# A change to a kernel

A Trainium2 kernel in raw Bass. Each change is traced through the code before it is run; then its result is given, and at the end why.

## The reference

~~~python
import numpy as np
import jax
import jax.numpy as jnp
def _softmax(x, axis=-1):
    return jax.nn.softmax(x, axis=axis)
def _gelu(x):
    return jax.nn.gelu(x, approximate=True)
def _silu(x):
    return jax.nn.silu(x)
def _sigmoid(x):
    return jax.nn.sigmoid(x)
def _layernorm(x, axis=-1, eps=1e-5):
    m = jnp.mean(x, axis=axis, keepdims=True)
    v = jnp.var(x, axis=axis, keepdims=True)
    return (x - m) / jnp.sqrt(v + eps)
def _scatter_add(tgt, idx, src, axis=0):
    return tgt.at[idx].add(src)
def _segment_sum(src, seg, n):
    return jax.ops.segment_sum(src, seg, n)
kernel_name = 'mk_adj_preln_d1_adj_256_915fe2'
def setup_inputs(seed: int = 0):
    np.random.seed(seed)
    _w = jnp.asarray
    def _rec_inputs():
        import jax
        import jax.numpy as jnp
        _gk = jax.random.key(seed)
        x = -0.0005207 + 1.001 * jax.random.normal(jax.random.fold_in(_gk, 1), (8192, 256), jnp.float32)
        _w = (1.0 + jnp.arange(8192, dtype=jnp.float32)) ** -0.5
        _w = _w / _w.mean()
        _pij = jnp.clip(0.00195312 * _w[:, None] * _w[None, :], 0.0, 1.0)
        _a = jax.random.uniform(jax.random.fold_in(_gk, 2), (8192, 8192)) < _pij
        adj = _a.astype(jnp.int32)
        return x, adj
    x, adj = _rec_inputs()
    def _L0_gnn_setup():
        import jax, jax.numpy as jnp
        import numpy as np
        N, D = (8192, 256)
        NEG_BIG = -9000000000000000.0
        key = jax.random.key(seed)
        k1, k2, k3 = jax.random.split(key, 3)
        h = jax.random.normal(k1, (N, D), dtype=jnp.float32)
        adj = jax.random.randint(k2, (N, N), 0, 2, dtype=jnp.int32)
        bound = np.sqrt(6.0 / (2 * D + 1)).astype(np.float32)
        a = jax.random.uniform(k3, (2 * D, 1), dtype=jnp.float32, minval=-bound, maxval=bound)
        return {'h': h, 'adj': adj, 'a': a}
    _L0_gnn_all = _L0_gnn_setup()
    _L0_gnn_in = {k: v for k, v in _L0_gnn_all.items() if k in ('a', )}
    del _L0_gnn_all
    return {
        "x": x,
        "adj": adj,
        "L0_gnn_a": _L0_gnn_in["a"],
    }
def reference(x, adj, L0_gnn_a):
    import jax
    import jax.numpy as jnp
    def _L0_gnn_ref(h, adj, a):
        import jax, jax.numpy as jnp
        import numpy as np
        N, D = (8192, 256)
        NEG_BIG = -9000000000000000.0
        d = h.shape[1]
        h1 = h @ a[:d]
        h2 = h @ a[d:]
        e = jax.nn.leaky_relu(h1 + h2.T, negative_slope=0.01)
        attention = jnp.where(adj > 0, e, NEG_BIG)
        attention = jax.nn.softmax(attention, axis=1)
        return attention @ h
    h = jnp.maximum(_layernorm(x, axis=-1), 0.0)
    x = x + _L0_gnn_ref(h, adj, L0_gnn_a)
    return x
_drawn_inputs = setup_inputs
def setup_inputs(seed=0):
    import zlib
    import numpy as np
    out = dict(_drawn_inputs(seed))
    spreads = {}
    factors = {}
    for name, (base, spread) in spreads.items():
        noise = np.random.default_rng([zlib.crc32(name.encode()), seed]).standard_normal(out[name].shape)
        drawn = base * np.exp(spread * noise) if base else spread * noise
        out[name] = jnp.asarray(drawn.astype(out[name].dtype))
    for name, factor in factors.items():
        out[name] = (out[name] * factor).astype(out[name].dtype)
    return out
~~~

## The kernel

This version passes the check below.

~~~python
import concourse.bass as bass
from concourse import mybir
from contextlib import ExitStack
from collections import namedtuple
Visit = namedtuple("Visit", "v n0 b c0 its prev pb f pa make phase made nxt head tail dt dt_next")
def masked_graph_attention(nc, x, adj, a, out):
    f32, f32r, i32, i8 = mybir.dt.float32, mybir.dt.float32r, mybir.dt.int32, mybir.dt.int8
    f8 = mybir.dt.float8e5
    ALU = mybir.AluOpType
    ACT = mybir.ActivationFunctionType
    ds = bass.ds
    P = 128
    N, D = x.shape
    G = 4
    BLK = P * G
    NB = N // BLK
    NT = N // P
    CI, PI = 2, 4
    NTOT = NB * NB // CI
    PAIR = 2 * BLK
    WC = D + 2
    HW = WC + 2
    HL, LL = 4, 2
    TAIL = 5
    TINY = 1e-37
    EPS = 1e-5
    SLOPE = 0.01
    HEADROOM = 35.0
    Q = NB // 4
    SH = NB // 2
    NPART = 3 * SH
    NFIN = 2 * SH
    WIDE = NB // CI
    MID, LATE = 1, 4
    N_MID = 2 * 6
    x_w = x.rearrange("(c p e) d -> c p e d", p=P, e=G)
    x_t = x.rearrange("(b t p) d -> b p t d", p=P, t=G)
    out_t = out.rearrange("(b t p) d -> b p t d", p=P, t=G)
    adj_turned = adj.rearrange("(b g r) j -> b r g j", r=32, g=4 * G)
    adj_v = adj.rearrange("(b t p) j -> b p t j", p=P, t=G)
    a_row = a.rearrange("k o -> o k")
    part = nc.dram_tensor("part_sums", (SH, P, G, WC), f32, kind="Internal").ap()
    r_dram = nc.dram_tensor("r_rows", (NB, BLK), f32, kind="Internal").ap()
    r_cols = r_dram.rearrange("c (p e) -> c p e", e=G)
    ctx = ExitStack()
    with ctx:
        def sb(name, shape, dt):
            return ctx.enter_context(nc.sbuf_tensor(name, shape, dt))
        def pb(name, shape, dt):
            return ctx.enter_context(nc.psum_tensor(name, shape, dt))
        def sem(name):
            return ctx.enter_context(nc.semaphore(name))
        h_hi = sb("h_hi", [P, NT, HW], f32r)
        h_lo = sb("h_lo", [P, NT, D], f32r)
        adj_in = sb("adj_in", [P, CI, G, BLK], i32)
        mask8 = sb("mask8", [P, CI, G, BLK], f8)
        x_last = adj_in[:, 0, 0:2, :].rearrange("p u j -> p (u j)").bitcast(f32).rearrange("p (e d) -> p e d", e=G)
        mask_words = mask8[:, :, :, :].rearrange("p c t j -> p (c t j)").bitcast(f32).rearrange(
            "p (c t w) -> p c t w", c=CI, t=G)
        W = sb("W", [P, 2, PAIR], f32)
        w_hi = sb("w_hi", [P, HL, PAIR], f32r)
        w_lo = sb("w_lo", [P, LL, PAIR], f32r)
        r_rep = sb("r_rep", [P, 2, BLK], f32)
        ident = sb("ident", [P, P], f32)
        one = sb("one", [P, 1], f32)
        ones = one[:, 0:1].to_broadcast([P, P])
        xb = sb("xb", [P, G, D], f32)
        xo = sb("xo", [P, G, WC], f32)
        hq = sb("hq", [P, G, D], f32)
        hb = sb("hb", [P, G, D], f32)
        stage = sb("stage", [P, G, WC], f32)
        hsum = sb("hsum", [P, D], f32)
        hmean, hshare = hb[:, 0, :], hb[:, 1, :]
        x_bufs = [xb[:, :, :], xo[:, :, 0:D]]
        x_ahead = W[:, 1, :].rearrange("p (e d) -> p e d", e=G)
        h_bufs = [hb[:, :, :], stage[:, :, 0:D]]
        prior = xo[:, :, :]
        r_all = sb("r_all", [P, NT], f32)
        g_all = sb("g_all", [P, NT], f32)
        q4 = sb("q4", [P, CI, G], f32)
        bst = sb("bst", [P, CI, G, 6], f32)
        mv = sb("mv", [P, CI, G, 2], f32)
        rstd = sb("rstd", [P, CI, G], f32)
        nmean = sb("nmean", [P, G], f32)
        shift = sb("shift", [P, CI, G], f32)
        zeros = sb("zeros", [P, G], f32)
        mhalf = sb("mhalf", [P, G], f32)
        h12 = sb("h12", [P, CI, 2, G], f32)
        anorm = sb("anorm", [P, 2], f32)
        nshift = sb("nshift", [P, 2], f32)
        nn = sb("nn", [P, 1], f32)
        fin = sb("fin", [P, 4, G], f32)
        dsum, zrow, den, rinv = fin[:, 0, :], fin[:, 1, :], fin[:, 2, :], fin[:, 3, :]
        eps = sb("eps", [P, G], f32)
        half = sb("half", [P, 2], f32)
        acc = pb("acc", [P, G, 512], f32)
        T = pb("T", [P, CI, BLK], f32)
        T8 = T[:, :, :].rearrange("p c w -> p (c w)").bitcast(i8).rearrange("p (c i e) -> p c e i", c=CI, e=G)
        a_ps = pb("a_ps", [P, 2 * D], f32)
        hs_ps = pb("hs_ps", [P, 512], f32)
        hs_acc = hs_ps[:, 0:D]
        r_first = acc[:, G - 1, :]
        s_a = sem("a_loaded")
        s_aps = sem("a_in_psum")
        s_adj = [sem(f"adj_loaded{i}") for i in range(CI)]
        s_x = [sem("x_even_loaded"), sem("x_odd_loaded")]
        s_xa = sem("x_ahead_loaded")
        s_xres = sem("x_rows_of_block_loaded")
        s_xlast = sem("x_of_last_block_loaded")
        s_tail = sem("last_block_step")
        s_rd = sem("r_stored")
        s_rr = sem("r_rep_loaded")
        s_r0 = sem("r_rep_first_ready")
        s_lay = sem("r_first_laid_out")
        s_const = sem("constants_ready")
        s_pool = sem("pool_step")
        s_mask = sem("mask_ready")
        s_gate = sem("convert_gate")
        s_pgate = sem("scale_gate")
        s_lgate = sem("load_gate")
        s_hq = sem("h_scaled")
        s_vgate = sem("aggregate_gate")
        s_T = sem("mask_transposed")
        s_turn = [sem(f"adj_turned_loaded{i}") for i in range(CI)]
        s_TV = sem("mask_transposed_by_vector")
        s_w = sem("w_ready")
        s_hi = sem("hi_ready")
        s_lo = sem("lo_ready")
        s_used = sem("pair_used")
        s_acc = sem("acc_done")
        s_free = sem("acc_evacuated")
        s_part = sem("part_stored")
        s_prior = sem("prior_part_loaded")
        s_add = sem("prior_part_added")
        s_den = sem("den_step")
        s_rinv = sem("rinv_ready")
        s_fin = sem("finish_step")
        s_y = sem("rows_normalised")
        s_o = sem("out_ready")
        s_out = sem("out_stored")
        s_bn = sem("bn_done")
        s_st = sem("stats_ready")
        s_rs = sem("rstd_ready")
        s_z = sem("normed_tiles")
        s_dot = sem("row_sums_done")
        s_ex = sem("exps_ready")
        s_hsum = sem("h_summed_by_tensor")
        s_hs = sem("h_summed_by_pool")
        s_hm = sem("h_total_ready")
        s_hh = sem("h_hi_ready")
        s_hl = sem("h_lo_ready")
        s_h0 = sem("first_h_hi_tiles")
        s_l0 = sem("first_h_lo_tiles")
        s_ns = sem("nshift_ready")
        s_mean = sem("h_mean_ready")
        block = ctx.enter_context(nc.Block())
        def run(eng, steps, h_made=None, h_summed=None):
            def visit(V):
                if V.its == 2:
                    steps(V, V.n0, V.c0, True, False, False)
                    steps(V, V.n0 + 1, V.c0 + CI, False, True, True)
                else:
                    steps(V, V.n0, V.c0, True, False, False)
                    steps(V, V.n0 + 1, V.c0 + CI, False, True, False)
                    with eng.Fori(2, V.its - 1) as it:
                        steps(V, V.n0 + it, V.c0 + it * CI, False, False, False)
                    steps(V, V.n0 + V.its - 1, V.c0 + (V.its - 1) * CI, False, False, True)
            def quarter(v, q, prev, make=None, phase=None, made=None, nxt=None, head=False, turn=False,
                        dt=MID, dt_next=MID):
                visit(Visit(v=v, n0=2 * v, b=v - SH * q, c0=Q * q, its=Q // CI, prev=prev,
                            pb=SH - 1 if turn else v - 1 - SH * q, f=None,
                            pa=v - SH - 1, make=make, phase=phase, made=made,
                            nxt=v + 1 - SH * q if nxt is None else nxt,
                            head=head, tail=False, dt=dt, dt_next=dt_next))
            def finals(m, prev):
                n0 = 2 * NPART + (2 + WIDE) * m
                visit(Visit(v=NPART + 2 * m, n0=n0, b=m, c0=NB - Q, its=Q // CI, prev=prev, pb=m + SH - 1, f=2 * m - 1,
                            pa=2 * SH - 1, make=None, phase=None, made=None, nxt=m + SH,
                            head=False, tail=False, dt=LATE, dt_next=LATE))
                tail = isinstance(m, int) and m == SH - 1
                visit(Visit(v=NPART + 2 * m + 1, n0=n0 + 2, b=m + SH, c0=0, its=WIDE, prev="rest", pb=m, f=2 * m,
                            pa=2 * SH + m, make=None, phase=None, made=None, nxt=None if tail else m + 1,
                            head=False, tail=tail, dt=LATE, dt_next=LATE))
            def two(j, q1, q2, prev1, prev2, nxt=None, dt=MID):
                quarter(5 + 2 * j, q1, prev1, make=SH + j, phase="early", made=SH - 1 + j, nxt=nxt, dt=dt)
                quarter(6 + 2 * j, q2, prev2, make=SH + j, phase="late", turn=q2 != q1)
            quarter(0, 0, None, head=True, dt=0, dt_next=0)
            quarter(1, 0, "first", make=Q, phase="whole", dt=0, dt_next=0)
            with eng.Fori(2, 5) as v:
                quarter(v, 0, "first", make=v + 3, phase="whole", made=v + 2, dt=0, dt_next=0)
            two(0, 0, 0, "first", "first", dt=0)
            two(1, 0, 1, "first", "first", nxt=0)
            with eng.Fori(2, 5) as j:
                two(j, 1, 1, "added", "added")
            two(5, 1, 2, "added", "added", nxt=0)
            with eng.Fori(6, 8) as j:
                two(j, 2, 2, "added", "added")
            quarter(21, 2, "added", made=NB - 1, dt_next=LATE)
            if h_made is not None:
                h_made()
            quarter(22, 2, "added", dt=LATE, dt_next=LATE)
            quarter(23, 2, "added", nxt=0, dt=LATE, dt_next=LATE)
            if h_summed is not None:
                h_summed()
            finals(0, "added")
            with eng.Fori(1, SH - 1) as m:
                finals(m, "full")
            finals(SH - 1, "full")
        @block.sync
        def _(sp):
            def load_x(c, parity, wait):
                if wait:
                    sp.wait_ge(s_z, G * (c - 1))
                sp.dma_start(x_bufs[parity], x_w[c]).then_inc(s_x[parity], 16)
            def load_more_x(c):
                sp.wait_ge(s_z, G * c)
                if isinstance(c, int) and c == Q:
                    sp.wait_ge(s_dot, 2 * G * Q + 2)
                sp.sem_inc(s_lgate, 1)
                sp.dma_start(x_bufs[0], x_w[c]).then_inc(s_x[0], 16)
            def load_adj(b, c, n, kc, wait, dt):
                if wait:
                    sp.wait_ge(s_mask, n * CI + kc - 1)
                    sp.sem_inc(s_lgate, 1)
                for q in range(4 if dt else 0):
                    sp.dma_start(adj_in[32 * q:32 * q + 32, kc, G - dt:G, :],
                                 adj_turned[b, :, 4 * (G - dt):4 * G, ds(c * BLK + q * P, P)]).then_inc(s_turn[kc], 16)
                if dt < G:
                    sp.dma_start(adj_in[:, kc, 0:G - dt, :], adj_v[b, :, 0:G - dt, ds(c * BLK, BLK)]
                                 ).then_inc(s_adj[kc], 16)
            def load_r(V):
                if V.head:
                    sp.wait_ge(s_aps, 1)
                    sp.wait_ge(s_dot, 2 * G * (Q - 1) + 2)
                    sp.wait_ge(s_rd, 16 * 2)
                else:
                    sp.wait_ge(s_rd, 16 * (V.nxt + 1))
                    sp.sem_inc(s_lgate, 1)
                    sp.wait_ge(s_w, PI * V.n0)
                    sp.sem_inc(s_lgate, 1)
                    sp.wait_ge(s_rr, 16 * V.v)
                sp.sem_inc(s_lgate, 1)
                sp.dma_start(r_rep[:, (V.v + 1) % 2, :], r_dram[ds(V.nxt, 1), :].partition_broadcast(P)).then_inc(
                    s_rr, 16)
            def steps(V, n, c, first, second, last):
                if V.head and first:
                    load_x(0, 0, False)
                    sp.dma_start(r_rep[:, 1, :], a_row.partition_broadcast(P)).then_inc(s_a, 16)
                    load_x(1, 1, False)
                for kc in range(CI):
                    if V.head and not first:
                        load_x(c + kc, kc, True)
                    if V.head and first and kc == 1:
                        sp.dma_start(x_ahead, x_w[2]).then_inc(s_xa, 16)
                    load_adj(V.b, c + kc, n, kc, not (V.head and first), V.dt)
                    if V.phase in ("early", "whole") and first and kc == 0:
                        load_more_x(V.make)
                    if V.nxt is not None and last and kc == (1 if V.head else 0):
                        load_r(V)
            run(sp, steps)
            sp.wait_ge(s_mask, NTOT * CI - 1)
            sp.dma_start(x_last, x_t[NB - 1]).then_inc(s_xlast, 16)
            for t in range(G):
                sp.wait_ge(s_tail, TAIL * (t + 1))
                sp.dma_start(out_t[NB - 1][:, t, :], x_last[:, t, :]).then_inc(s_out, 16)
            sp.wait_ge(s_out, 16 * (NFIN - 1 + G))
        @block.gpsimd
        def _(pool):
            nc.gpsimd.memset(ident[:], 0.0).then_inc(s_pool, 1)
            nc.gpsimd.memset(one[:], 1.0)
            nc.gpsimd.memset(mhalf[:], -0.5)
            nc.gpsimd.memset(half[:], 0.5)
            nc.gpsimd.memset(eps[:], EPS)
            nc.gpsimd.memset(zeros[:], 0.0)
            nc.gpsimd.memset(hsum[:], 0.0).then_inc(s_hs, 1)
            pool.wait_ge(s_pool, 1)
            nc.gpsimd.affine_select(out=ident[:], in_=ident[:], compare_op=ALU.not_equal, fill=1.0, base=0,
                                    pattern=[[-1, P]], channel_multiplier=1).then_inc(s_const, 1)
            pool.wait_ge(s_const, 1)
            def norm(c, parity):
                pool.wait_ge(s_st, c + 1)
                if not isinstance(c, int) or c > 1:
                    pool.wait_ge(s_z, G * (c - 1) if isinstance(c, int) and c < Q else G * c)
                nc.gpsimd.tensor_tensor(rstd[:, parity, :], mv[:, parity, :, 1], eps[:], ALU.add).then_inc(s_pool, 1)
                if not isinstance(c, int) or c > 0:
                    pool.wait_ge(s_rs, c)
                nc.gpsimd.tensor_tensor(nmean[:], zeros[:], mv[:, parity, :, 0], ALU.subtract)
                step = 2 if isinstance(c, int) and c == 0 else 2 * c + 4
                pool.wait_ge(s_pool, step)
                nc.gpsimd.tensor_tensor(rstd[:, parity, :], rstd[:, parity, :], mhalf[:], ALU.pow).then_inc(s_pool, 1)
                pool.wait_ge(s_pool, step + 1)
                nc.gpsimd.tensor_tensor(shift[:, parity, :], nmean[:], rstd[:, parity, :], ALU.mult).then_inc(s_rs, 1)
            def shift_of_exps():
                pool.wait_ge(s_dot, 2)
                nc.gpsimd.tensor_tensor(nshift[:], anorm[:], half[:], ALU.pow).then_inc(s_pool, 1)
                pool.wait_ge(s_pool, 4)
                nc.gpsimd.tensor_scalar(anorm[:], nshift[:], -float(D) ** 0.5, HEADROOM,
                                        ALU.mult, ALU.add).then_inc(s_pool, 1)
                pool.wait_ge(s_pool, 5)
                nc.gpsimd.tensor_scalar(nn[:], anorm[:, 0:1], anorm[:, 1:2], 0.0, ALU.min, ALU.min).then_inc(s_ns, 1)
            def first_rest_h():
                pool.wait_ge(s_hq, 1)
                pool.wait_ge(s_h0, 1)
                nc.gpsimd.tensor_tensor(h_hi[:, 0:G, D + 1:WC], q4[:, 0, :].rearrange("p (e o) -> p e o", o=1),
                                        h_hi[:, 0:G, D:D + 1].bitcast(f32), ALU.subtract)
                for e in range(G):
                    if e < G - 1:
                        pool.wait_ge(s_h0, e + 2)
                    else:
                        pool.wait_ge(s_hh, 1)
                    nc.gpsimd.tensor_tensor(h_lo[:, e:e + 1, 0:D], hq[:, e:e + 1, :], h_hi[:, e:e + 1, 0:D].bitcast(f32),
                                            ALU.subtract).then_inc(s_hl if e == G - 1 else s_l0, 1)
            def scale_h(c, parity):
                h = h_bufs[parity]
                pool.wait_ge(s_z, G * (c + 1))
                pool.wait_ge(s_ex, c + 1)
                if not isinstance(c, int) or c > 0:
                    pool.wait_ge(s_hl, c)
                pool.sem_inc(s_pgate, 1)
                for e in range(G):
                    last = nc.gpsimd.tensor_scalar(hq[:, e, :], h[:, e, :], q4[:, parity, e:e + 1], 1.0,
                                                   ALU.mult, ALU.mult)
                last.then_inc(s_hq, 1)
            def sum_rows(c):
                for e in range(G):
                    pool.wait_ge(s_hs, G * (c - Q) + e + 1)
                    nc.gpsimd.tensor_tensor(hsum[:], hsum[:], hb[:, e, :], ALU.add).then_inc(s_hs, 1)
            def rest_h(c, parity):
                pool.wait_ge(s_hh, c + 1)
                pool.wait_ge(s_hq, c + 1)
                tiles = ds(G * c, G)
                for e in range(G):
                    tile = ds(G * c + e, 1)
                    nc.gpsimd.tensor_tensor(h_lo[:, tile, 0:D], hq[:, e:e + 1, :], h_hi[:, tile, 0:D].bitcast(f32),
                                            ALU.subtract)
                nc.gpsimd.tensor_tensor(h_hi[:, tiles, D + 1:WC],
                                        q4[:, parity, :].rearrange("p (e o) -> p e o", o=1),
                                        h_hi[:, tiles, D:D + 1].bitcast(f32), ALU.subtract).then_inc(s_hl, 1)
            def add_prior(V):
                pool.wait_ge(s_prior, 16 * (V.pa + 1))
                pool.wait_ge(s_free, G * V.v)
                for t in range(G):
                    last = nc.gpsimd.tensor_tensor(stage[:, t, :], stage[:, t, :], prior[:, t, :], ALU.add)
                last.then_inc(s_add, 1)
            def finish(f, t):
                i = G * f + t
                if t == 0:
                    pool.wait_ge(s_xres, 16 * (f + 1))
                pool.wait_ge(s_y, i + 1)
                nc.gpsimd.tensor_tensor(xb[:, t, :], xb[:, t, :], stage[:, t, 0:D], ALU.add).then_inc(s_fin, 1)
                pool.wait_ge(s_fin, i + 1)
                nc.gpsimd.tensor_tensor(xb[:, t, :], xb[:, t, :], hshare, ALU.add).then_inc(s_o, 1)
            def steps(V, n, c, first, second, last):
                if V.head and first:
                    norm(0, 0)
                    shift_of_exps()
                    norm(1, 1)
                    scale_h(0, 0)
                    first_rest_h()
                    norm(2, 0)
                    scale_h(1, 1)
                    rest_h(1, 1)
                    norm(3, 1)
                if V.head and not first:
                    for m in (2, 3):
                        scale_h(m, m % CI)
                        rest_h(m, m % CI)
                if V.made is not None and first:
                    scale_h(V.made, 0)
                    sum_rows(V.made)
                if V.prev in ("added", "rest") and first:
                    add_prior(V)
                if V.phase in ("early", "whole") and first:
                    norm(V.make, 0)
                if V.made is not None and first:
                    rest_h(V.made, 0)
                if V.prev in ("full", "rest") and second:
                    for t in range(G):
                        finish(V.f, t)
            run(pool, steps)
        @block.scalar
        def _(act):
            def h_rows(c, parity, tiles):
                h = h_bufs[parity]
                xs = x_bufs[parity]
                if 0 in tiles:
                    act.wait_ge(s_rs, c + 1)
                    if isinstance(c, int) and c < Q:
                        if c == 2:
                            act.wait_ge(s_x[0], 32)
                        if c > 1:
                            act.wait_ge(s_hl, c - 1)
                            act.wait_ge(s_hsum, c - 1)
                    else:
                        act.wait_ge(s_hq, c)
                        act.wait_ge(s_hh, c)
                        if isinstance(c, int) and c == Q:
                            act.wait_ge(s_hsum, Q)
                        else:
                            act.wait_ge(s_hs, G * (c - Q) + 1)
                for e in tiles:
                    nc.scalar.activation(h[:, e, :], xs[:, e, :], ACT.Relu, bias=shift[:, parity, e:e + 1],
                                         scale=rstd[:, parity, e:e + 1]).then_inc(s_z, 1)
            def exps(c, parity):
                k = ds(G * c, G)
                act.wait_ge(s_dot, 2 * G * (c + 1) + 2)
                if isinstance(c, int) and c < Q:
                    if c == 0:
                        act.wait_ge(s_ns, 1)
                    if c > 1:
                        act.wait_ge(s_hl, c - 1)
                else:
                    act.wait_ge(s_hl, c)
                nc.scalar.activation(r_all[:, k], h12[:, parity, 0, :], ACT.Exp, bias=nn[:], scale=1.0 - SLOPE)
                nc.scalar.activation(g_all[:, k], h12[:, parity, 1, :], ACT.Exp, bias=nn[:], scale=SLOPE - 1.0)
                nc.scalar.activation(q4[:, parity, :], h12[:, parity, 1, :], ACT.Exp, bias=nn[:]).then_inc(s_ex, 1)
            def store_r(c):
                act.wait_ge(s_ex, c + 1)
                if not isinstance(c, int) or c > 0:
                    act.wait_ge(s_rd, 16 * c)
                act.dma_start(r_cols[c], r_all[:, ds(G * c, G)]).then_inc(s_rd, 16)
            def round_h(c, parity, tiles):
                h = h_bufs[parity]
                if 0 in tiles:
                    act.wait_ge(s_z, G * (c + 1))
                    act.wait_ge(s_ex, c + 1)
                for e in tiles:
                    nc.scalar.activation(h_hi[:, ds(G * c + e, 1), 0:D], h[:, e:e + 1, :], ACT.Copy,
                                         scale=q4[:, parity, e:e + 1])
                if G - 1 in tiles:
                    nc.scalar.activation(h_hi[:, ds(G * c, G), D:D + 1],
                                         q4[:, parity, :].rearrange("p (e o) -> p e o", o=1), ACT.Copy).then_inc(s_hh, 1)
            def first_round_h(tiles):
                if 0 in tiles:
                    act.wait_ge(s_z, G)
                    act.wait_ge(s_ex, 1)
                    nc.scalar.activation(h_hi[:, 0:G, D:D + 1], q4[:, 0, :].rearrange("p (e o) -> p e o", o=1),
                                         ACT.Copy).then_inc(s_h0, 1)
                for e in tiles:
                    nc.scalar.activation(h_hi[:, e:e + 1, 0:D], hb[:, e:e + 1, :], ACT.Copy,
                                         scale=q4[:, 0, e:e + 1]).then_inc(s_hh if e == G - 1 else s_h0, 1)
            def convert(n, kc, wait, dt):
                if dt < G:
                    act.wait_ge(s_adj[kc], 16 * (n + 1))
                if dt:
                    act.wait_ge(s_turn[kc], 64 * (n - N_MID + 1))
                if dt == G:
                    act.wait_ge(s_TV, (n - N_MID) * CI + kc - 1)
                elif wait:
                    act.wait_ge(s_T, n * CI + kc - 1)
                act.sem_inc(s_gate, 1)
                nc.scalar.activation(mask8[:, kc, :, :].rearrange("p t j -> p (t j)"),
                                     adj_in[:, kc, :, :].rearrange("p t j -> p (t j)"),
                                     ACT.Sign, bias=mhalf[:, 0:1], scale=1.0, saturate=False).then_inc(s_mask, 1)
            def round_w(g, k, wait):
                act.wait_ge(s_w, g + 1)
                if wait:
                    act.wait_ge(s_used, g + 1 - HL)
                nc.scalar.activation(w_hi[:, k % HL, :], W[:, k % 2, :], ACT.Relu).then_inc(s_hi, 1)
            def evacuate(V):
                if V.prev in ("first", "added"):
                    if isinstance(V.v, int) and V.v == 1:
                        act.wait_ge(s_hl, Q)
                        act.wait_ge(s_hsum, Q)
                    else:
                        act.wait_ge(s_part, 16 * (V.v - 1))
                elif isinstance(V.f, int) and V.f == 0:
                    act.wait_ge(s_part, 16 * NPART)
                else:
                    act.wait_ge(s_o, G * V.f)
                for t in range(G):
                    if t < G - 1:
                        act.wait_ge(s_acc, (G - 1) * (V.v - 1) + t + 1)
                    else:
                        act.wait_ge(s_used, PI * V.n0)
                    nc.scalar.activation(stage[:, t, :], acc[:, t, 0:WC], ACT.Copy).then_inc(s_free, 1)
            def store_part(V):
                if V.prev == "first":
                    act.wait_ge(s_free, G * V.v)
                    act.dma_start(part[V.pb], stage[:, :, :]).then_inc(s_part, 16)
                else:
                    act.wait_ge(s_add, V.pa + 1)
                    act.dma_start(part[V.pb], stage[:, :, :]).then_inc(s_part, 16)
            def load_prior(V):
                if isinstance(V.pa, int) and V.pa == 0:
                    act.wait_ge(s_z, G * Q)
                else:
                    act.wait_ge(s_add, V.pa)
                act.wait_ge(s_part, 16 * (V.pa + 1))
                act.dma_start(prior, part[V.pb]).then_inc(s_prior, 16)
            def load_x_again(V):
                if isinstance(V.f, int) and V.f == 0:
                    act.wait_ge(s_z, G * NB)
                else:
                    act.wait_ge(s_out, 16 * V.f)
                act.dma_start(xb[:, :, :], x_t[V.pb]).then_inc(s_xres, 16)
            def normalise(f, t):
                i = G * f + t
                if t == 0:
                    act.wait_ge(s_rinv, f + 1)
                if not isinstance(f, int) or i > 0:
                    act.wait_ge(s_o, i)
                nc.scalar.activation(stage[:, t, 0:D], stage[:, t, 0:D], ACT.Copy, scale=rinv[:, t:t + 1])
                nc.scalar.activation(hshare, hmean, ACT.Copy, scale=zrow[:, t:t + 1]).then_inc(s_y, 1)
            def store_out(V):
                act.wait_ge(s_o, G * (V.f + 1))
                act.dma_start(out_t[V.pb], xb[:, :, :]).then_inc(s_out, 16)
            def begin():
                act.wait_ge(s_a, 16)
                nc.scalar.activation(a_ps[:, :], r_rep[:, 1, :], ACT.Copy).then_inc(s_aps, 1)
                act.wait_ge(s_const, 1)
                h_rows(0, 0, range(G))
                convert(0, 0, False, 0)
                exps(0, 0)
                h_rows(1, 1, [0, 1])
                act.wait_ge(s_lay, 1)
                nc.scalar.activation(r_rep[:, 0, :], r_first, ACT.Copy).then_inc(s_r0, 1)
                first_round_h([0, 1])
            def head_chunk(m):
                round_w(2 * m, 2 * m % PI, 2 * m >= HL)
                if m == 0:
                    first_round_h([2, 3])
                    store_r(0)
                if m + 1 < Q:
                    h_rows(m + 1, (m + 1) % CI, [2, 3])
                convert((m + 1) // CI, (m + 1) % CI, m > 0, 0)
                round_w(2 * m + 1, (2 * m + 1) % PI, 2 * m + 1 >= HL)
                if m + 1 < Q:
                    exps(m + 1, (m + 1) % CI)
                    if m + 2 < Q:
                        h_rows(m + 2, m % CI, [0, 1])
                    round_h(m + 1, (m + 1) % CI, range(G))
                    store_r(m + 1)
            def side_work(V, k):
                if V.made is not None:
                    if k == 0:
                        round_h(V.made, 0, [0, 1])
                    if k == 2:
                        round_h(V.made, 0, [2, 3])
                        store_r(V.made)
                if V.prev is not None:
                    if k == 1:
                        evacuate(V)
                if V.phase == "whole":
                    if k == 3:
                        h_rows(V.make, 0, [0, 1])
                    if k == 4:
                        h_rows(V.make, 0, [2, 3])
                if V.phase == "early":
                    if k == 6:
                        h_rows(V.make, 0, [0, 1])
                    if k == 7:
                        h_rows(V.make, 0, [2, 3])
                if V.phase in ("whole", "late") and k == 7:
                    exps(V.make, 0)
                if V.prev in ("first", "added") and k == 4:
                    store_part(V)
                if V.prev in ("added", "rest") and k == 0:
                    load_prior(V)
                if V.prev in ("full", "rest") and k == 2:
                    load_x_again(V)
                if V.prev == "full":
                    if 3 <= k < 3 + G:
                        normalise(V.f, k - 3)
                    if k == 7:
                        store_out(V)
                if V.prev == "rest":
                    if 4 <= k < 4 + G:
                        normalise(V.f, k - 4)
                    if k == 2 * PI:
                        store_out(V)
            def steps(V, n, c, first, second, last):
                if V.head and first:
                    begin()
                if V.head:
                    for m in (c, c + 1):
                        head_chunk(m)
                    return
                for k in range(PI):
                    kc = k // 2
                    if k % 2 == 0 and not (V.tail and last and kc == 1):
                        convert(n + (kc + 1) // CI, (kc + 1) % CI, True, V.dt_next if last and kc == 1 else V.dt)
                    round_w(n * PI + k, k, True)
                    if first:
                        side_work(V, k)
                    if second:
                        side_work(V, PI + k)
                    if last and V.prev == "rest":
                        side_work(V, 2 * PI + k)
            def mean():
                act.wait_ge(s_hm, 1)
                act.wait_ge(s_hl, NB)
                nc.scalar.activation(hmean, hs_acc, ACT.Copy, scale=1.0 / N).then_inc(s_mean, 1)
            run(act, steps, h_summed=mean)
        @block.vector
        def _(dve):
            def stats(c, parity, loaded, tiles):
                ahead = isinstance(c, int) and c == 2
                xs = x_ahead if ahead else x_bufs[parity]
                if 0 in tiles:
                    if ahead:
                        dve.wait_ge(s_xa, 16)
                    else:
                        dve.wait_ge(s_x[parity], 16 * loaded)
                    if not isinstance(c, int) or c > 1:
                        dve.wait_ge(s_rs, c - 1 if isinstance(c, int) and c < Q else c)
                for e in tiles:
                    last = nc.vector.bn_stats(bst[:, parity, e, :], xs[:, e, :])
                if G - 1 in tiles:
                    last.then_inc(s_bn, 1)
                    dve.wait_ge(s_bn, c + 1)
                    dve.sem_inc(s_vgate, 1)
                    for e in range(G):
                        last = nc.vector.bn_aggr(mv[:, parity, e, :], bst[:, parity, e, :])
                    last.then_inc(s_st, 1)
            def scores(c, parity, tiles):
                h = h_bufs[parity]
                early = isinstance(c, int) and c < Q
                out = [xo[:, 0, 0:D], xo[:, 1, 0:D]]
                if early:
                    out = [xb[:, 0, :], xb[:, 1, :]] if c == Q - 1 else [r_rep[:, 1, 0:D], r_rep[:, 1, D:2 * D]]
                if 0 in tiles:
                    if early:
                        if c > 1:
                            dve.wait_ge(s_ex, c - 1)
                    else:
                        dve.wait_ge(s_ex, c)
                for e in tiles:
                    dve.wait_ge(s_z, G * c + e + 1)
                    for j in range(2):
                        dve.wait_ge(s_dot, 2 * G * c + 2 * e + j + 1)
                        nc.vector.scalar_tensor_tensor(out[j], h[:, e, :], 1.0, a_ps[:, j * D:(j + 1) * D],
                                                       ALU.mult, ALU.mult, accum_out=h12[:, parity, j, e:e + 1]
                                                       ).then_inc(s_dot, 1)
            def transpose_mask(V, n, kc):
                g = n * CI + kc
                t = G - V.dt
                if V.dt < G:
                    dve.wait_ge(s_T, g + 1)
                else:
                    dve.wait_ge(s_mask, g + 1)
                dve.sem_inc(s_vgate, 1)
                nc.vector.transpose(T[:, kc, t * P:], mask_words[:, kc, t:G, :]).then_inc(s_TV, 1)
            def weights(V, c, c_tot, g, k, wait):
                if V.dt < G:
                    dve.wait_ge(s_T, c_tot + 1)
                if V.dt:
                    dve.wait_ge(s_TV, c_tot - CI * N_MID + 1)
                if wait:
                    dve.wait_ge(s_lo, g - 1)
                for u in range(2):
                    e = 2 * (k % 2) + u
                    last = nc.vector.scalar_tensor_tensor(W[:, k % 2, u * BLK:(u + 1) * BLK], r_rep[:, V.v % 2, :],
                                                          g_all[:, ds(G * c + e, 1)], T8[:, k // 2, e, :],
                                                          ALU.max, ALU.mult)
                last.then_inc(s_w, 1)
            def subtract(g, k, wait):
                dve.wait_ge(s_hi, g + 1)
                if wait:
                    dve.wait_ge(s_used, g + 1 - LL)
                nc.vector.scalar_tensor_tensor(w_lo[:, k % LL, :], W[:, k % 2, :], 0.0, w_hi[:, k % HL, :].bitcast(f32),
                                               ALU.max, ALU.subtract).then_inc(s_lo, 1)
            def denominators(V):
                if V.prev == "rest":
                    dve.wait_ge(s_add, V.pa + 1)
                else:
                    dve.wait_ge(s_free, G * V.v)
                f = V.f
                if not isinstance(f, int) or f > 0:
                    dve.wait_ge(s_y, G * f)
                nc.vector.tensor_tensor(dsum[:], stage[:, :, D], stage[:, :, D + 1], ALU.add).then_inc(s_den, 1)
                dve.wait_ge(s_den, 3 * f + 1)
                nc.vector.tensor_scalar(zrow[:], dsum[:], 0.0, None, ALU.is_equal).then_inc(s_den, 1)
                dve.wait_ge(s_den, 3 * f + 2)
                nc.vector.tensor_tensor(den[:], zrow[:], dsum[:], ALU.add).then_inc(s_den, 1)
                dve.wait_ge(s_den, 3 * f + 3)
                nc.vector.reciprocal(rinv[:], den[:]).then_inc(s_rinv, 1)
            stats(0, 0, 1, range(G))
            dve.wait_ge(s_a, 16)
            for j in range(2):
                nc.vector.scalar_tensor_tensor(stage[:, j, 0:D], r_rep[:, 1, j * D:(j + 1) * D], 1.0,
                                               r_rep[:, 1, j * D:(j + 1) * D], ALU.mult, ALU.mult,
                                               accum_out=anorm[:, j:j + 1]).then_inc(s_dot, 1)
            stats(1, 1, 1, range(G))
            dve.wait_ge(s_aps, 1)
            scores(0, 0, range(G))
            stats(2, 0, 2, range(G))
            dve.wait_ge(s_r0, 1)
            def side_work(V, k):
                if V.phase == "whole":
                    if k == 1:
                        stats(V.make, 0, V.make - 1, [0, 1])
                    if k == 2:
                        stats(V.make, 0, V.make - 1, [2, 3])
                    if k >= 4:
                        scores(V.make, 0, [k - 4])
                if V.phase == "early" and 1 <= k <= 4:
                    stats(V.make, 0, V.make - 1, [k - 1])
                if V.phase == "late" and k >= 4:
                    if k == 4 and V.prev == "added":
                        dve.wait_ge(s_add, V.pa + 1)
                    scores(V.make, 0, [k - 4])
                if (V.prev, k) in (("full", 3), ("rest", 4)):
                    denominators(V)
            def steps(V, n, c, first, second, last):
                if first and not V.head:
                    dve.wait_ge(s_rr, 16 * V.v)
                for k in range(PI):
                    kc = k // 2
                    g = n * PI + k
                    if V.head:
                        m = c + kc if V.head else None
                        dve.wait_ge(s_ex, m + 1)
                        weights(V, m, n * CI + kc, g, k, not (first and k < 2))
                        if m + 1 < Q:
                            scores(m + 1, (kc + 1) % CI, [0, 1] if k % 2 == 0 else [2, 3])
                        if g == 2:
                            stats(3, 1, 2, range(G))
                        subtract(g, k, not (first and k < LL))
                    else:
                        if V.dt and k % 2 == 0:
                            transpose_mask(V, n, kc)
                        if not (isinstance(V.v, int) and V.v == 1 and first and k < 2):
                            subtract(g - 2, (k + 2) % 4, True)
                        if first:
                            side_work(V, k)
                        if second:
                            side_work(V, PI + k)
                        weights(V, c + kc, n * CI + kc, g, k, True)
            run(dve, steps)
            for k in range(2, 4):
                subtract(NTOT * PI - 4 + k, k, True)
            dve.wait_ge(s_xlast, 16)
            dve.wait_ge(s_mean, 1)
            dve.wait_ge(s_y, G * (NFIN - 1))
            for t in range(G):
                if t < G - 1:
                    dve.wait_ge(s_acc, (G - 1) * (NPART + NFIN - 1) + t + 1)
                else:
                    dve.wait_ge(s_used, NTOT * PI)
                col = slice(t, t + 1)
                d_hi, d_lo = acc[:, t, D:D + 1], acc[:, t, D + 1:WC]
                nc.vector.tensor_scalar(zrow[:, col], d_hi, d_lo, 0.0, ALU.add, ALU.is_equal).then_inc(s_tail, 1)
                nc.vector.tensor_scalar(den[:, col], d_hi, d_lo, TINY, ALU.add, ALU.max).then_inc(s_tail, 1)
                dve.wait_ge(s_tail, TAIL * t + 1)
                nc.vector.scalar_tensor_tensor(x_last[:, t, :], hmean, zrow[:, col], x_last[:, t, :],
                                               ALU.mult, ALU.add).then_inc(s_tail, 1)
                dve.wait_ge(s_tail, TAIL * t + 2)
                nc.vector.reciprocal(rinv[:, col], den[:, col]).then_inc(s_tail, 1)
                dve.wait_ge(s_tail, TAIL * t + 4)
                nc.vector.scalar_tensor_tensor(x_last[:, t, :], acc[:, t, 0:D], rinv[:, col], x_last[:, t, :],
                                               ALU.mult, ALU.add).then_inc(s_tail, 1)
        @block.tensor
        def _(pe):
            pe.wait_ge(s_const, 1)
            def transpose_mask(n, kc, wait, dt):
                g = n * CI + kc
                if dt == G:
                    return
                pe.wait_ge(s_mask, g + 1)
                if wait:
                    pe.wait_ge(s_w, 2 * (g - 1))
                for t in range(G - dt):
                    last = nc.tensor.transpose(T[:, kc, t * P:(t + 1) * P], mask_words[:, kc, t, :], ident[:])
                last.then_inc(s_T, 1)
            def lay_out_first_r():
                pe.wait_ge(s_ex, 1)
                cells = r_first.rearrange("p (q e) -> p e q", e=G)
                for e in range(G):
                    last = nc.tensor.transpose(cells[:, e, :], r_all[:, e:e + 1].to_broadcast([P, P]), ident[:])
                last.then_inc(s_lay, 1)
            def sum_h(c, parity):
                h = h_bufs[parity]
                pe.wait_ge(s_z, G * (c + 1))
                for e in range(G):
                    last = nc.tensor.matmul(hs_acc, ones, h[:, e, :], start=c == 0 and e == 0,
                                            stop=False, skip_group_check=True)
                last.then_inc(s_hsum, 1)
            def add_row_sums():
                pe.wait_ge(s_hs, G * (NB - Q) + 1)
                nc.tensor.matmul(hs_acc, ones, hsum[:], start=False, stop=True,
                                 skip_group_check=True).then_inc(s_hm, 1)
            def row_tile(c, k, t, start, stop):
                for u in range(2):
                    tile = G * c + 2 * (k % 2) + u
                    cols = slice(u * BLK + t * P, u * BLK + (t + 1) * P)
                    rhs_hi = h_hi[:, ds(tile, 1), 0:WC].rearrange("p o w -> p (o w)")
                    rhs_lo = h_lo[:, ds(tile, 1), :].rearrange("p o w -> p (o w)")
                    nc.tensor.matmul(acc[:, t, 0:WC], w_hi[:, k % HL, cols], rhs_hi,
                                     start=start and u == 0, stop=False)
                    nc.tensor.matmul(acc[:, t, 0:D], w_hi[:, k % HL, cols], rhs_lo, start=False, stop=False)
                    last = nc.tensor.matmul(acc[:, t, 0:WC], w_lo[:, k % LL, cols], rhs_hi,
                                            start=False, stop=stop and u == 1)
                return last
            def products(V, c, g, k, start, stop):
                pe.wait_ge(s_hi, g + 1)
                pe.wait_ge(s_lo, g + 1)
                for t in range(G):
                    if start and not V.head:
                        pe.wait_ge(s_free, G * (V.v - 1) + t + 1)
                    last = row_tile(c, k, t, start, stop)
                    if stop and t < G - 1:
                        last.then_inc(s_acc, 1)
                last.then_inc(s_used, 1)
            def last_products(c, g, k):
                pe.wait_ge(s_hi, g + 1)
                pe.wait_ge(s_lo, g + 1)
                for t in range(2):
                    row_tile(c, k, t, False, False)
                pe.wait_ge(s_hi, g + 2)
                pe.wait_ge(s_lo, g + 2)
                for t in range(2):
                    row_tile(c, k + 1, t, False, True).then_inc(s_acc, 1)
                row_tile(c, k, 2, False, False)
                row_tile(c, k + 1, 2, False, True).then_inc(s_acc, 1)
                row_tile(c, k, 3, False, False).then_inc(s_used, 1)
                row_tile(c, k + 1, 3, False, True).then_inc(s_used, 1)
            def steps(V, n, c, first, second, last):
                if V.head and first:
                    transpose_mask(0, 0, False, 0)
                    lay_out_first_r()
                    sum_h(0, 0)
                if first and not V.head and V.its == 2:
                    pe.wait_ge(s_hl, V.c0 + Q)
                for k in range(PI):
                    kc = k // 2
                    m = c + kc if V.head else None
                    if V.head and m == 0 and k == 0:
                        pe.wait_ge(s_l0, 2)
                    elif V.head:
                        pe.wait_ge(s_hl, m + 1)
                    if V.tail and last and kc == 1:
                        if k == 2:
                            last_products(c + kc, n * PI + k, k)
                        continue
                    products(V, c + kc, n * PI + k, k, first and k == 0, last and k == PI - 1)
                    if k % 2 == 0 and V.head:
                        transpose_mask((m + 1) // CI, (m + 1) % CI, m > 0, 0)
                    elif k % 2 == 0 and not (V.tail and last):
                        transpose_mask(n + 1, kc, True, V.dt_next if last else V.dt)
                    if V.head and k % 2 == 1 and m + 1 < Q:
                        sum_h(m + 1, (m + 1) % CI)
                    if V.head and k % 2 == 1 and m + 1 == Q:
                        transpose_mask(n + 1, 1, True, 0)
            run(pe, steps, h_made=add_row_sums)
_INS = ['x', 'adj', 'L0_gnn_a']
def kernel(**inputs):
    import numpy as _np
    import concourse.bacc as _bacc
    from concourse import mybir as _mybir
    from concourse.bass_utils import run_bass_kernel_spmd as _run
    nc = _bacc.Bacc("TRN2", target_bir_lowering=False, num_devices=1)
    arrays, args = {}, []
    for name in _INS:
        v = _np.ascontiguousarray(inputs[name])
        arrays[f"in_{name}_dram"] = v
        args.append(nc.dram_tensor(f"in_{name}_dram", v.shape, _mybir.dt.from_np(v.dtype), kind="ExternalInput").ap())
    shape = inputs["x"].shape
    args.append(nc.dram_tensor("out_dram", shape, _mybir.dt.from_np(_np.dtype("float32")), kind="ExternalOutput").ap())
    masked_graph_attention(nc, *args)
    r = _run(nc, [arrays], core_ids=[0])
    return r.results[0]["out_dram"]
~~~

## The check

Each version is built for the chip and then run in the instruction-level simulator with its race detector on. The run must end, and the outputs must be finite and agree with the reference within bounds. A version can fail by a data race, a semaphore race, a deadlock, NaN or inf, wrong values, a read of memory that it has not written, or a refusal by the build. The simulator fills memory that was never written with NaN and refuses most reads of bytes that still belong to an earlier tile.

## Change 1, to the kernel above

~~~diff
--- before.py
+++ after.py
@@ -31,7 +31,7 @@
     NPART = 3 * SH
     NFIN = 2 * SH
     WIDE = NB // CI
-    MID, LATE = 1, 4
+    MID, LATE = 1, 2
     N_MID = 2 * 6
     x_w = x.rearrange("(c p e) d -> c p e d", p=P, e=G)
     x_t = x.rearrange("(b t p) d -> b p t d", p=P, t=G)
@@ -125,6 +125,7 @@
         s_TV = sem("mask_transposed_by_vector")
         s_w = sem("w_ready")
         s_hi = sem("hi_ready")
+        s_lo0 = sem("lo_first_half_ready")
         s_lo = sem("lo_ready")
         s_used = sem("pair_used")
         s_acc = sem("acc_done")
@@ -646,10 +647,10 @@
                     dve.wait_ge(s_T, c_tot + 1)
                 if V.dt:
                     dve.wait_ge(s_TV, c_tot - CI * N_MID + 1)
-                if wait:
-                    dve.wait_ge(s_lo, g - 1)
                 for u in range(2):
                     e = 2 * (k % 2) + u
+                    if wait:
+                        dve.wait_ge(s_lo if u else s_lo0, g - 1)
                     last = nc.vector.scalar_tensor_tensor(W[:, k % 2, u * BLK:(u + 1) * BLK], r_rep[:, V.v % 2, :],
                                                           g_all[:, ds(G * c + e, 1)], T8[:, k // 2, e, :],
                                                           ALU.max, ALU.mult)
@@ -658,8 +659,11 @@
                 dve.wait_ge(s_hi, g + 1)
                 if wait:
                     dve.wait_ge(s_used, g + 1 - LL)
-                nc.vector.scalar_tensor_tensor(w_lo[:, k % LL, :], W[:, k % 2, :], 0.0, w_hi[:, k % HL, :].bitcast(f32),
-                                               ALU.max, ALU.subtract).then_inc(s_lo, 1)
+                for u in range(2):
+                    half_pair = slice(u * BLK, (u + 1) * BLK)
+                    nc.vector.scalar_tensor_tensor(w_lo[:, k % LL, half_pair], W[:, k % 2, half_pair], 0.0,
+                                                   w_hi[:, k % HL, half_pair].bitcast(f32),
+                                                   ALU.max, ALU.subtract).then_inc(s_lo if u else s_lo0, 1)
             def denominators(V):
                 if V.prev == "rest":
                     dve.wait_ge(s_add, V.pa + 1)
~~~

### Trace

1. Hunks in order.
   - `LATE` goes from 4 to 2. This touches `load_adj`, `convert`, both `transpose_mask` functions and `weights`, on `adj_in`, `mask8`, `T`, `s_adj`, `s_turn`, `s_T` and `s_TV`.
   - A semaphore `s_lo0` is added.
   - `weights` waits per half: u=0 on `s_lo0`, u=1 on `s_lo`, both at `g - 1`.
   - `subtract` becomes two instructions of 512 columns, which increment `s_lo0` and then `s_lo`.

2. Constants: NB=16, Q=4, SH=8, NTOT=128, NPART=24, NFIN=16, WIDE=8, N_MID=12. Visits 0 to 5 (n 0 to 11) have dt 0. Visits 6 to 21 (n 12 to 43) have dt 1. Visits 22, 23 and all finals (n 44 to 127) had dt 4 and now have 2.

3. Do the two loads cover `adj_in[:, kc]` once? At dt=2 the turned loads write `[32q:32q+32, kc, 2:4, :]`, 32x1024 elements, from groups 8:16 times 128 columns, also 32x1024. The plain load writes `[:, kc, 0:2, :]`. The destinations are disjoint. Groups 8 to 15 of 32 rows are rows 256 to 511 of the block, exactly t=2 and 3. The layout is complete.

4. Do the load counts meet the waits? `convert` with dt<G waits `s_adj[kc] >= 16 * (n + 1)`. The old late phase never incremented `s_adj`, so a stale count would hang. Now `if dt < G` loads at every n: n=44 waits 720, after 45 loads, and n=127 waits 2048, after 128. `s_turn` rises 64 per n from n=12: n=44 waits 64*33=2112, and n=127 waits 7424. The next load into a slot waits `s_mask >= n*CI+kc-1`, the conversion of chunk g-2, which itself waited for both earlier totals. Two generations of DMA therefore never share a count in flight. Counts agree.

5. Does `mask8` get overwritten while VectorE reads it? At dt=2, `convert` waits only `s_T >= g-1`, which covers TensorE's half of chunk g-2. VectorE reads `mask_words[:, kc, 2:4, :]` of that chunk. Take chunk 91, converted at n=45, k=0. ScalarE has just run `round_w(179)`, which waits `s_w >= 180`. Pair 179 belongs to chunk 89, and VectorE's `weights` waits `s_TV >= 89-24+1` before writing it. The transpose of chunk 89 is thus complete. Chunk 92 at k=2 follows `round_w(181)`, pair 181 of chunk 90, likewise. At the head of finals the same sequence holds, since pairs are numbered continuously.

6. PSUM bank `T[:, kc]`, 512 fp32, is one bank. TensorE writes columns 0:256 and VectorE writes 256:512. The Trainium skill (PSUM) makes same bank and quadrant a collision even at disjoint columns. VectorE waits `s_T >= g+1` because dt<G, so TensorE's transposes of chunk g are done. TensorE's next write to that bank, for g+2, waits `s_w >= 2(g+1)`, which includes both pairs of chunk g read through `T8`. With g=91: wait 92 first, then 184. Meanwhile TensorE may write only the other bank. No collision.

7. Chunk values: VectorE's transpose takes `mask_words[:, kc, 2:4, :]`, 2x128 words, into 256 columns. Block q, group g gives `T[32q+w, 32g+r]`, column j=128q+4w+e=4p+e, matching the `e` view of `T8` and TensorE's part, where partition is word index p. Shapes are legal, whole 32x32 blocks with 4-byte words.

8. Can the late phase deadlock now that TensorE transposes? At the end of a visit, n0-1, k=2, TensorE needs chunk 2n0+1 converted. ScalarE does this at n0, k=0, before `round_w(4*n0)` and before `evacuate` at k=1. That conversion needs `s_T >= 2n0`, chunk 2n0-1, transposed by TensorE one n earlier. VectorE's transpose of chunk 2n0 needs a TensorE transpose issued at n0-1, k=0, before any `s_free` wait. TensorE's own `s_w >= 2(g-1)` for g=2n0+1 is 4n0, satisfied by pair 4n0-1, whose `weights` needs only `subtract(4n0-3)` and chunk 2n0-1. `subtract(4n0-3)` waits `s_used >= 4n0-4`, pairs up to 4n0-5, already passed. `normalise` waits on `s_rinv`, produced by `denominators` at VectorE k=3 or 4, after `s_free` or `s_add`; neither needs a later chunk. The chain is acyclic.

9. Tail, n=127: TensorE skips transposes (`V.tail and last`), and chunks 254 and 255 were transposed at n=126. ScalarE converts 255 at k=0. `x_last` overlays `adj_in[:, 0, 0:2]`, loaded after `s_mask >= 255`, so chunk 254 was read. The plain load that now fills those bytes was awaited by that conversion. Closed.

10. The `dt_next` handover at visit 21 to 22: TensorE at n=43 transposes chunks 88 and 89 with dt 2, ScalarE converts 88 with `dt_next` 2 and 89 with visit 22's dt 2, and the loads for n=44 use dt 2. All agree.

11. The split subtract. `weights` for g overwrites `W[:, k%2]`, last read by `subtract(g-2)` and `round_w(g-2)`. u=0 waits `s_lo0 >= g-1`, the completion of half 0 of `subtract(g-2)`. The u=1 subtract may still run, but reads columns 512:1024 only. `round_w(g-2)` read both halves, and `subtract(g-2)` waited `s_hi >= g-1` earlier on this queue. Trips: g=0,1 no wait; g=2 waits 1, after `subtract(0)`; g=511 waits 510, after `subtract(509)`. Every call issues one increment of each.

12. TensorE waits only on `s_lo`; does that cover half 0 of `w_lo`? Both halves are VectorE instructions in order, and the Trainium skill (TensorE) calls that queue strict FIFO. The caveat about early starts concerns reading a predecessor's output; here neither half reads the other's. The u=1 instruction, same size and issued later, carries `s_lo`, like `last.then_inc(s_w, 1)` in `weights`. WAR on `w_lo[k%LL]` closes by the `s_used >= g+1-LL` wait ahead of both halves. `w_hi` reuse follows `s_used`, which follows `s_lo`.

13. Builder matters: operands keep dtypes, `half_pair` shadows nothing, one semaphore is added. The nested loop of finals gains dynamic waits and a plain load. Register pressure there is not determinable from the lines, a modest residual risk.

14. Forecast: no fault was found. The riskiest access is the early overwrite of `W` half 0 while the other half's subtract runs, closed by `dve.wait_ge(s_lo if u else s_lo0, g - 1)`. Next is the shared bank of `T`, closed by `dve.wait_ge(s_T, g + 1)` and `pe.wait_ge(s_w, 2 * (g - 1))`. A pass is expected.

Verdict before the run: it passes the check (chance of passing: 88 in 100).

### Result

The version passed the check. It also gave the right result on a Trainium2 chip.

## Why change 1 passed

A near version failed with a data race:

~~~text
RaceCondition: Single-core race (core 0)
WRITE(W) without proper synchronization with prior op READ(W) which is DVE instruction #90, but this WRITE is only synchronized with DVE instructions through #89.
Prior Instruction I-5521 : DVE TensorScalarPtr wait:S[pair_used]>=6 out=[dt.float32r@w_lo_set+1024:[[2048, 128], [1, 1024]]] in=[dt.float32@W_set+1024:[[2048, 128], [1, 1024]], 0, dt.float32@w_hi_set+3072:[[4096, 128], [1, 1024]]] op0=AluOpType.max reverse0=False op1=AluOpType.subtract reverse1=False apply_transpose=False is_tensor_scalar_addr=False is_scalar_tensor_tensor=True is_tensor_tensor_scan=False negate_second_output=False  update:S[lo_ready]++1
[cut]
~~~

From that version to this one:

~~~diff
--- before.py
+++ after.py
@@ -32,5 +32,5 @@
     NFIN = 2 * SH
     WIDE = NB // CI
-    MID, LATE = 1, 4
+    MID, LATE = 1, 2
     N_MID = 2 * 6
     x_w = x.rearrange("(c p e) d -> c p e d", p=P, e=G)
@@ -126,4 +126,5 @@
         s_w = sem("w_ready")
         s_hi = sem("hi_ready")
+        s_lo0 = sem("lo_first_half_ready")
         s_lo = sem("lo_ready")
         s_used = sem("pair_used")
@@ -649,4 +650,6 @@
                 for u in range(2):
                     e = 2 * (k % 2) + u
+                    if wait:
+                        dve.wait_ge(s_lo if u else s_lo0, g - 1)
                     last = nc.vector.scalar_tensor_tensor(W[:, k % 2, u * BLK:(u + 1) * BLK], r_rep[:, V.v % 2, :],
                                                           g_all[:, ds(G * c + e, 1)], T8[:, k // 2, e, :],
@@ -657,6 +660,9 @@
                 if wait:
                     dve.wait_ge(s_used, g + 1 - LL)
-                nc.vector.scalar_tensor_tensor(w_lo[:, k % LL, :], W[:, k % 2, :], 0.0, w_hi[:, k % HL, :].bitcast(f32),
-                                               ALU.max, ALU.subtract).then_inc(s_lo, 1)
+                for u in range(2):
+                    half_pair = slice(u * BLK, (u + 1) * BLK)
+                    nc.vector.scalar_tensor_tensor(w_lo[:, k % LL, half_pair], W[:, k % 2, half_pair], 0.0,
+                                                   w_hi[:, k % HL, half_pair].bitcast(f32),
+                                                   ALU.max, ALU.subtract).then_inc(s_lo if u else s_lo0, 1)
             def denominators(V):
                 if V.prev == "rest":
~~~

The easiest place to break was reuse of `W[:, k % 2, :]`. The pair g weights overwrite what `subtract(g-2)` reads on the same VectorE queue. The checker's rule, from the message, is that a later write needs synchronisation with the earlier read; queue order did not count.

The near version had one full-width subtract and, inside `weights`, no wait on the subtract's semaphore; the waits on `s_T` and `s_TV` there do not cover that read. The message's reader waits for `pair_used>=6`, so `g + 1 - LL` gives g = 7, k = 3, reading `W` slot 1. The next write there in the code is pair 9, in visit 1. The message does not name the writer; it is likely pair 9's.

This version adds `dve.wait_ge(s_lo if u else s_lo0, g - 1)` before each half. For g = 9 both waits ask for 8, so the corresponding halves of subtracts 0 to 7 have completed. The split matters because `s_lo0` covers only columns 0:512 of that subtract, so the write of columns 512:1024 has to wait on `s_lo`, raised by the second half; each wait precedes the write of its own half. The original kernel had one wait on `s_lo` before the loop.

The Trainium skill (VectorE) warns of stale same-engine reads after writes. The near version on a chip: not run.

The trace in hindsight. The forecast was right. Step 11 decided it: the first guarded pair, g=2, waits for 1, and g=511 waits for 510, each count supplied once per half by `subtract`. The result settles step 13's doubt about registers, since the build went through. It also agrees with step 12 that `s_lo`, raised by the second half, was enough for TensorE's reads of both halves under the checker; the correct chip run is one observation, not a proof of that ordering. Step 13 named its register estimate as undeterminable from the lines; no other step rested on left-out code.

To carry over. When a VectorE instruction that reads a reused buffer is split into halves with separate semaphores, check that each later write of a half comes after a wait for the completion count of that half's own reader or of a later VectorE compute instruction, or after an explicit drain, even on the same queue.
